# A change to a kernel

A Trainium2 kernel in raw Bass. Each change is traced through the code before it is run; then its result is given, and at the end why.

## The inputs

From the reference program:

~~~python
kernel_name = 'mk_vit_tower_postln_d1_tok_img256_r4_6442ec'
~~~

The reference program's inputs, by name, type and shape:

~~~text
x: float32 [32, 1, 224, 224]
L0_tok_W: float32 [64, 49]
L0_tok_b: float32 [64]
L0_tok_pos: float32 [1, 1024, 64]
L0_attn_Wq: float32 [64, 64]
L0_attn_bq: float32 [64]
L0_attn_Wk: float32 [64, 64]
L0_attn_bk: float32 [64]
L0_attn_Wv: float32 [64, 64]
L0_attn_bv: float32 [64]
L0_attn_Wo: float32 [64, 64]
L0_attn_bo: float32 [64]
L0_ffn_gate_w: float32 [64, 8]
L0_ffn_gate_b: float32 [8]
L0_ffn_w1: float32 [8, 64, 256]
L0_ffn_b1: float32 [8, 256]
L0_ffn_w2: float32 [8, 256, 64]
L0_ffn_b2: float32 [8, 64]
~~~

## The kernel

This version passes the check below. Parts that the changes do not touch are left out, as marked.

~~~python
from contextlib import ExitStack
import numpy as np
import concourse.bass as bass
from concourse import mybir
F32 = mybir.dt.float32
F32R = mybir.dt.float32r
BF16 = mybir.dt.bfloat16
U32 = mybir.dt.uint32
ALU = mybir.AluOpType
ACT = mybir.ActivationFunctionType
AX = mybir.AxisListType
NB = 32
S = 1024
D = 64
PATCH = 49
P = 128
NT = S // P
T = NB * S
E = 8
FF = 256
CAP = -(-5 * T // (4 * E))
EPS = 1e-5
FAR = float(1 << 20)
FMAX = 3.4028235e38
ROW = D + 2
KTOK = D + 1 + PATCH
KA = D + 1
CG = D + E
GH = CG + 2
GP = D - 1 + GH
GT = CG + 1
HALF = 512
HB = FF // P
W1C = FF + 1
W2C = HB * D + HB
UNIT = 256
UT = UNIT // P
PAIRS = 2
CT = PAIRS * UT
REGION = T + UNIT
DUMMY = E * REGION
SLOTS = DUMMY + UNIT
BIG = float(1 << 19)
PACK = 1 << 19
NC = (NB * S // UNIT + E) // 4
HOST = [*range(6, NB + 1)]
INSIDE = len(HOST)
def image_of(c):
    if c < INSIDE:
        return (HOST[c] - 3) // 2 * 2
    for n in (NB - 4, NB - 2):
        if c < n - 1:
            return n
    return NB - 1
IMAGE = [image_of(c) for c in range(NC)]
TABLES = sorted(set(IMAGE))
TAKEN = [4 * IMAGE.count(n) for n in TABLES]
STARTS = [sum(TAKEN[:i]) for i in range(len(TABLES))]
UNITS = sum(TAKEN)
LEFT = max(TAKEN)
LAST = IMAGE.index(NB - 1)
NBUF = 3
NOUT = 4
WIDE = (P, P, 1, E, E, NT, E, E * E, LEFT, E, E + 1)
DEEP = (KTOK, D, D, D, E, 1, KA)
def build(nc, x, posT, wqk, wide, deep, w1, w2, out):
    slots = nc.dram_tensor("slots", (SLOTS, ROW), F32, kind="Internal").ap()
    with ExitStack() as ctx:
        def sb(name, shape, dt=F32):
            return ctx.enter_context(nc.sbuf_tensor(name, shape, dt))
        def ps(name, shape):
            return ctx.enter_context(nc.psum_tensor(name, shape, F32))
        def sem(name):
            return ctx.enter_context(nc.semaphore(name))
        def views(tile, widths):
            at, parts = 0, []
            for w in widths:
                parts.append(tile[:, at:at + w])
                at += w
            return parts
# ... lines 81 to 185 left out
        b_rs = sb("b_rs", [P, NT])
        b_o = sb("b_o", [P, NOUT, NT, D])
        b_ix = sb("b_ix", [P, NOUT, NT], U32)
        p_misc = ps("p_misc", [P, 2, HALF])
        p_sm = ps("p_sm", [P, 2, HALF])
        p_st = ps("p_st", [P, 2, HALF])
        p_u = ps("p_u", [P, 2, HALF])
        def flat(t):
            return t[:, :, :].rearrange("p a b -> p (a b)")
        def tiles(t, w):
            return t[:, :, 0:4 * w].rearrange("p a (t c) -> p a t c", c=w)
        def four(ap):
            return ap.rearrange("p (a t) c -> p a t c", a=2)
        def per_token(ap, n):
            return ap.unsqueeze(2).broadcast_to([P, NT, n])
        def per_column_e(ap, n):
            return ap.unsqueeze(1).broadcast_to([P, n, E])
        def per_column(ap, n):
            return ap.unsqueeze(1).broadcast_to([P, NT, n])
        def unit_rows(at):
            return slots[bass.ds(at, UNIT), :].rearrange("(p j) w -> p j w", j=UT)
        out_rows = out.rearrange("b s d -> (b s) d")
        turned = tiles(p_misc, GT)
        p_pos = p_sm[:, 1, 0:NT * E].rearrange("p (j e) -> p j e", e=E)
        p_cnt = p_sm[:, 1, NT * E:NT * E + E]
        def banks(c):
            if c < INSIDE:
                return p_misc[:, 0, :], (p_misc, p_misc), p_misc[:, 0, :]
            return p_st[:, 0, :], (p_misc, p_u), p_sm[:, 0, :]
        def back_place(c):
            return p_misc[:, 1, :] if c < INSIDE and HOST[c] < NB else p_st[:, 1, :]
        def turned_back(c):
            return back_place(c).rearrange("p (j u d) -> p u j d", j=CT, d=D)
        w_loaded = sem("w_loaded")
        x_loaded = [sem(f"x_loaded{i}") for i in range(2)]
        spread_qk = [sem(f"spread_qk{i}") for i in range(3)]
        spread_r = [sem(f"spread_r{i}") for i in range(2)]
        free_stored = sem("free_stored")
        table_step = sem("table_step")
        table_ready = sem("table_ready")
        scattered = [sem(f"scattered{i}") for i in range(2)]
        const_set = sem("const_set")
        pool_set = sem("pool_set")
        setup_v = sem("setup_v")
        setup_p = sem("setup_p")
        raw_loaded = sem("raw_loaded")
        xh_ready = sem("xh_ready")
        xl_ready = sem("xl_ready")
        qk_done = sem("qk_done")
        hi_ready = sem("hi_ready")
        lo_ready = sem("lo_ready")
        v_done = sem("v_done")
        v_ready = sem("v_ready")
        sm_done = sem("sm_done")
        max_done = sem("max_done")
        mt_done = sem("mt_done")
        shift_ready = sem("shift_ready")
        st_done = sem("st_done")
        exp_done = sem("exp_done")
        pv_done = sem("pv_done")
        u_ready = sem("u_ready")
        turn_done = sem("turn_done")
        tail_v = sem("tail_v")
        t_ready = sem("t_ready")
        tail_g = sem("tail_g")
        uc_ready = sem("uc_ready")
        sq_ready = sem("sq_ready")
        vs_ready = sem("vs_ready")
        rstd_ready = sem("rstd_ready")
        gap_ready = sem("gap_ready")
        ex_ready = sem("ex_ready")
        oh_ready = sem("oh_ready")
        pos_done = sem("pos_done")
        pos_read = sem("pos_read")
        prob_ready = sem("prob_ready")
        c_loaded = [sem(f"c_loaded{i}") for i in range(NBUF)]
        b_x_ready = sem("b_x_ready")
        b_t_done = sem("b_t_done")
        b_xT_ready = sem("b_xT_ready")
        b_h_done = sem("b_h_done")
        b_relu = sem("b_relu")
        b_y_done = sem("b_y_done")
        b_yT_ready = sem("b_yT_ready")
        b_back_done = sem("b_back_done")
        b_p_ready = sem("b_p_ready")
        b_clip_ready = sem("b_clip_ready")
        b_n_ready = sem("b_n_ready")
        b_num_ready = sem("b_num_ready")
        b_u_ready = sem("b_u_ready")
        b_mu_ready = sem("b_mu_ready")
        b_mm_ready = sem("b_mm_ready")
        b_c_ready = sem("b_c_ready")
        b_sq_ready = sem("b_sq_ready")
        b_vs_ready = sem("b_vs_ready")
        b_sd_ready = sem("b_sd_ready")
        b_rs_ready = sem("b_rs_ready")
        b_o_ready = sem("b_o_ready")
        b_scattered = [sem(f"b_scattered{i}") for i in range(NOUT)]
        set_link = sem("set_link")
        pool_step = sem("pool_step")
        POOL_SET = 2
        GS = 13
        NW = 5
        def of_parity(n, p, per):
            return (per // 2) * n + per - (per // 2) * p
        def run_windows(step, rounds):
            for b in range(-2, NB + 2):
                step(b, b % 6, lambda k: (b + k) // 3, lambda k: 0 <= b + k < NB)
            order = [chunk_of(NB - 1), chunk_of(NB), *range(INSIDE, LAST), None, None, *range(LAST, NC), None, None]
            rounds(zip(order[2:], order[1:], order))
        def chunk_of(b):
            return HOST.index(b) if b in HOST else None
        def max_place(n, j):
            return p_st if isinstance(n, int) and n == 0 and j % 2 else p_sm
        def after(eng, s, value):
            if not isinstance(value, int) or value > 0:
                eng.wait_ge(s, value)
        def wait_apart(eng, s, value):
            if not isinstance(value, int):
                value = eng.lower_val(value)
                eng.wait_ge(w_loaded, 16 * NW)
            if not isinstance(value, int) or value > 0:
                eng.wait_ge(s, value)
        block = ctx.enter_context(nc.Block())
        @block.sync
        def _(sp):
            for dst, src in ((c_deep[:, :], deep), (w_qk[:, :], wqk), (c_wide[:, :], wide),
                             (xt[0:D, 0, :], posT), (xt[0:D, 1, :], posT)):
                sp.dma_start(dst, src).then_inc(w_loaded, 16)
            for p in range(2):
                sp.dma_start(xt[KA:KTOK, p, :], x[p, :, :]).then_inc(x_loaded[p], 16)
            sp.dma_start(xr[KA:KTOK, :], x[1, :, :]).then_inc(raw_loaded, 16)
            def store_free_rows():
                sp.wait_ge(pool_set, POOL_SET)
                for e in range(E + 1):
                    sp.dma_start(unit_rows(e * REGION), free[:, :, :]).then_inc(free_stored, 16)
            def load_patches(n, p):
                sp.wait_ge(v_done, 2 * n - 2)
                sp.wait_ge(w_loaded, 16 * NW)
                sp.dma_start(xt[KA:KTOK, p, :], x[n, :, :]).then_inc(x_loaded[p], 16)
            def load_chunk(c):
                r = c % NBUF
                sp.wait_ge(table_ready, TABLES.index(IMAGE[c]) + 1)
                at, e = [], []
                for u in range(2 * PAIRS):
                    named = sp.value_load(tab[0:1, 2 * PAIRS * c + u:2 * PAIRS * c + u + 1], min_val=0,
                                          max_val=PACK * (E - 1) + DUMMY)
                    at.append((named & (PACK - 1)).with_bounds(min_val=0, max_val=DUMMY))
                    e.append((named >> 19).with_bounds(min_val=0, max_val=E - 1))
                if c == 0:
                    sp.wait_ge(free_stored, 16 * (E + 1))
                for p in range(2):
                    sp.wait_ge(scattered[p], 16 * NT * ((IMAGE[c] + 2 - p) // 2))
                if c >= NBUF:
                    sp.wait_ge(b_u_ready, c - NBUF + 1)
                    sp.wait_ge(b_yT_ready, c - NBUF + 1)
                for k in range(2 * PAIRS):
                    v, u = k // 2, k % 2
                    t = slice(v * UT, (v + 1) * UT)
                    sp.dma_start(b_in[:, r, u, t, :], unit_rows(at[k])).then_inc(c_loaded[r], 16)
                    sp.dma_start(b_w1[u * D:(u + 1) * D, r, v, :],
                                 w1[bass.ds(e[k], 1), :, :].rearrange("a k f -> (a k) f")).then_inc(c_loaded[r], 16)
                    sp.dma_start(b_w2[:, r, v, u, :], w2[bass.ds(e[k], 1), :, :].rearrange("a k f -> (a k) f"))\
                        .then_inc(c_loaded[r], 16)
            def step(b, c, third, has):
                par, tri = c % 2, (c + 2) % 3
                if b == 2:
                    store_free_rows()
                if has(2):
                    made, used = sp.lower_val(b + 3), sp.lower_val(NT * b)
                    sp.wait_ge(hi_ready, made)
                    sp.wait_ge(lo_ready, made)
                    if has(-1):
                        sp.wait_ge(st_done, used)
                    for dst, src in ((mQ[tri][0:D, :], hi[par][0:D, :]), (mQ[tri][D:P, :], hi[par][0:D, :]),
                                     (sK[tri][0:D, :], hi[par][D:P, :]), (sK[tri][D:P, :], lo[par][D:P, :])):
                        sp.dma_start(dst.bitcast(F32), src.bitcast(F32)).then_inc(spread_qk[tri], 16)
                if has(4):
                    sp.wait_ge(xl_ready, b + 4)
                    sp.wait_ge(w_loaded, 16 * NW)
                    sp.dma_start(xr[KA:KTOK, :], x[b + 4, :, :]).then_inc(raw_loaded, 16)
                if chunk_of(b + 1) is not None:
                    load_chunk(chunk_of(b + 1))
                if has(3) and has(0):
                    load_patches(b + 3, 1 - par)
                if has(2):
                    if has(0):
                        sp.wait_ge(st_done, NT * b + NT)
                    for dst, src in ((mR[par][0:D, :], lo[par][0:D, :]), (sR[par][0:D, :], hi[par][D:P, :])):
                        sp.dma_start(dst.bitcast(F32), src.bitcast(F32)).then_inc(spread_r[par], 16)
                if has(3) and has(1) and not has(0):
                    load_patches(b + 3, 1 - par)
            def rounds(alone):
                for c in range(INSIDE, NC):
                    load_chunk(c)
            run_windows(step, rounds)
            for r in range(NOUT):
                sp.wait_ge(b_scattered[r], 16 * NT * len(range(r, NC, NOUT)))
        @block.tensor
        def _(pe):
            pe.wait_ge(w_loaded, 16 * NW)
            pe.wait_ge(setup_v, 1)
            pe.matmul(p_misc[0:D, 0, 0:D], w_v[:, :], w_oTp[:, :], start=True, stop=True)
            pe.matmul(p_misc[0:D, 1, 0:E], c_centre[:, :], w_g[:, :], start=True, stop=True)
            pe.matmul(p_sm[0:D, 0, 0:1], w_oTp[:, :], w_bv[:, :], start=True, stop=True)\
                .then_inc(setup_p, 1)
            pe.wait_ge(setup_v, 2)
            pe.matmul(p_st[0:KA, 0, 0:CG], w_bl[:, :], w_cg[:, :], start=True, stop=True)
            pe.matmul(p_st[:, 1, 0:CG], w_lj[:, :], w_cg[:, :], start=True, stop=True)\
                .then_inc(setup_p, 1)
            pe.matmul(p_u[0:KTOK, 0, 0:2 * D], w_e[:, :], w_qk[:, :], start=True, stop=True)
            pe.wait_ge(setup_v, 3)
            pe.matmul(p_u[0:KTOK, 1, 0:GP], w_e[:, :], w_all[:, :], start=True, stop=True)\
                .then_inc(setup_p, 1)
            pe.wait_ge(setup_v, 4)
            def qk_product(n, p):
                pe.wait_ge(xl_ready, n + 1)
                if isinstance(n, int) and n == 1:
                    pe.wait_ge(lo_ready, 1)
                after(pe, v_ready, 2 * n - 2)
                if chunk_of(n - 3) is not None:
                    pe.wait_ge(b_yT_ready, chunk_of(n - 3) + 1)
                for w, part in ((w_qkh, xh), (w_qkh, xl), (w_qkl, xh)):
                    for a in range(2):
                        last = pe.matmul(p_misc[:, a, :], w[:, :], part[0:KTOK, a * HALF:(a + 1) * HALF],
                                         start=(w is w_qkh and part is xh), stop=(w is w_qkl))
                last.then_inc(qk_done, 1)
            def project(n, p, r, qk_next):
                if r == 0:
                    pe.wait_ge(x_loaded[p], of_parity(n, p, 16))
                    if qk_next:
                        pe.wait_ge(lo_ready, n + 2)
                    after(pe, t_ready, n - 1)
                    if chunk_of(n - 1) is not None:
                        pe.wait_ge(b_xT_ready, chunk_of(n - 1) + 1)
                    if chunk_of(n - 2) is not None:
                        pe.wait_ge(b_p_ready, chunk_of(n - 2) + 1)
                else:
                    pe.wait_ge(v_ready, 2 * n + 1)
                    if chunk_of(n - 1) is not None:
                        pe.wait_ge(b_relu, HB * (chunk_of(n - 1) + 1))
                for j in range(4):
                    t = 4 * r + j
                    last = pe.matmul(p_misc[:, j // 2, (j % 2) * GP:(j % 2 + 1) * GP],
                                     xt[0:KTOK, p, t * P:(t + 1) * P], w_px[:, :], start=True, stop=True)
                last.then_inc(v_done, 1)
            def max_scores(n, t, nth, j):
                if j == 0:
                    pe.wait_ge(spread_qk[t], 64 * nth + 64)
                    after(pe, shift_ready, n)
                    after(pe, pos_read, n - 2)
                after(pe, max_done, j - 1 if isinstance(n, int) and n == 0 else NT * n + j)
                for a, keys in ((0, sK[t]), (1, hi[n % 2])):
                    h = slice(a * D, (a + 1) * D)
                    last = pe.matmul(max_place(n, j)[:, a, :], mQ[t][h, j * P:(j + 1) * P],
                                     keys[h, a * HALF:(a + 1) * HALF], start=True, stop=True)
                last.then_inc(sm_done, 1)
            def max_turn(n, p):
                wait_apart(pe, max_done, NT * n + NT)
                pe.transpose(p_sm[0:NT, 0, 0:P], mx[:, p, :], c_id[:, :]).then_inc(mt_done, 1)
            def scores(n, p, t, k):
                if k == 0:
                    pe.wait_ge(spread_r[p], of_parity(n, p, 32))
                    pe.wait_ge(shift_ready, n + 1)
                after(pe, exp_done, NT * n + k)
                for a in range(2):
                    pe.matmul(p_st[:, a, :], sK[t][:, k * P:(k + 1) * P],
                              mQ[t][:, a * HALF:(a + 1) * HALF], start=True, stop=False)
                for a in range(2):
                    last = pe.matmul(p_st[:, a, :], sR[p][0:D + NT, k * P:(k + 1) * P],
                                     mR[p][0:D + NT, a * HALF:(a + 1) * HALF], start=False, stop=True)
                last.then_inc(st_done, 1)
            def weighted_sum(n, p, r, halves=(0, 1)):
                if r == 0:
                    pe.wait_ge(v_ready, 2 * n + 2)
                    after(pe, u_ready, n)
                pe.wait_ge(exp_done, NT * n + 2 * r + 2)
                for a in halves:
                    for k in (2 * r, 2 * r + 1):
# ... lines 465 to 470 left out
            def turn_sums(n, qk_next):
                pe.wait_ge(u_ready, n + 1)
                if qk_next:
                    pe.wait_ge(lo_ready, n + 4)
                else:
                    after(pe, v_ready, 2 * min(n + 2, NB))
                    if chunk_of(n) is not None:
                        pe.wait_ge(b_yT_ready, chunk_of(n) + 1)
                for j in range(NT):
                    last = pe.matmul(p_misc[:, j // 4, (j % 4) * GT:(j % 4 + 1) * GT],
                                     uu[:, j * P:(j + 1) * P], w_j[:, :], start=True, stop=True)
                last.then_inc(turn_done, 1)
            def rows_turn(c):
# ... lines 484 to 486 left out
                if c < INSIDE:
                    pe.wait_ge(t_ready, min(HOST[c], NB))
                elif c == INSIDE:
                    pe.wait_ge(exp_done, NT * NB)
                else:
                    pe.wait_ge(b_xT_ready, c)
                for j in range(CT):
                    last = pe.transpose(banks(c)[0][:, j * P:(j + 1) * P], b_x[:, j, :], c_id[:, :])
                last.then_inc(b_t_done, 1)
            def turn_back(c):
                place = back_place(c)
                pe.wait_ge(b_yT_ready, c + 1)
                if c >= 1:
                    pe.wait_ge(b_p_ready, c)
                for j in range(CT):
                    last = pe.transpose(place[:, j * P:(j + 1) * P], b_yT[:, j // UT, j % UT * P:(j % UT + 1) * P], c_id[:, :])
                last.then_inc(b_back_done, 1)
            def up(c, f):
                r, place = c % NBUF, banks(c)[1][f]
                if f == 0:
                    pe.wait_ge(b_xT_ready, c + 1)
                    if c < INSIDE:
                        pe.wait_ge(v_ready, min(2 * (HOST[c] + 1) + 1, 2 * NB))
                        after(pe, b_p_ready, c)
                    elif c == INSIDE:
                        pe.wait_ge(t_ready, NB)
                if c < INSIDE and f == 1:
# ... lines 514 to 524 left out
            def down(c):
                r, place = c % NBUF, banks(c)[2]
                pe.wait_ge(b_relu, HB * (c + 1))
                if c < INSIDE:
                    pe.wait_ge(v_ready, min(2 * (HOST[c] + 1) + 2, 2 * NB))
                elif c == INSIDE:
                    pe.wait_ge(shift_ready, NB)
                if c >= 1:
# ... lines 533 to 540 left out
            def positions(n):
                pe.wait_ge(oh_ready, n + 1)
                after(pe, tail_g, GS * n)
                pe.wait_ge(max_done, NT * min(n + 3, NB) if isinstance(n, int) else NT * n + 3 * NT)
                if n in TABLES:
                    pe.matmul(p_cnt, ones16[:, :], acc[:, :], start=True, stop=False)
                    pe.matmul(p_cnt, ones16[:, :], ohs[:, :], start=False, stop=True)
                pe.matmul(p_pos, ones16[:, :], per_column(acc[:, :], E), start=True, stop=False)
                for j in range(NT):
                    pe.matmul(p_pos[:, j:NT, :], id16[:, :],
                              oh[:, j, :].unsqueeze(1).broadcast_to([P, NT - j, E]),
                              start=False, stop=False, skip_group_check=j > 0)
                pe.matmul(p_pos, strict16[:, :], per_column(ohs[:, :], E), start=False, stop=True)\
                    .then_inc(pos_done, 1)
            def step(b, c, third, has):
                par = c % 2
                q = 1 - par
                if has(0):
                    max_turn(b, par)
                if has(-2):
                    positions(b - 2)
                if has(2):
                    qk_product(b + 2, par)
                for k in range(NT):
                    if has(0):
                        scores(b, par, c % 3, k)
                    if has(-1):
                        if k == 0:
                            weighted_sum(b - 1, q, 3)
                        if k == 1:
                            turn_sums(b - 1, has(2))
                    if k == 2 and has(0):
                        weighted_sum(b, par, 0, (0,))
                    m, back = chunk_of(b), chunk_of(b - 1)
                    if m is not None and k == 2:
                        rows_turn(m)
                    if back is not None and b <= NB and k == 2:
                        pe.wait_ge(t_ready, min(b, NB))
                        turn_back(back)
                    if m is not None and k in (4, 5):
                        up(m, k - 4)
                    if m is not None and k == 7:
                        down(m)
                    if has(1):
                        max_scores(b + 1, (c + 1) % 3, third(1), k)
                        if k in (3, 6):
                            project(b + 1, q, k // 6, has(2))
                    if has(0):
                        if k == 2:
                            weighted_sum(b, par, 0, (1,))
                        if k in (4, 5):
                            weighted_sum(b, par, 1, (k - 4,))
                        if k == 7:
                            weighted_sum(b, par, 2)
            def rounds(alone):
                for c, back, _ in alone:
                    if c is not None:
                        rows_turn(c)
                    if back is not None:
                        if back == INSIDE - 1:
                            pe.wait_ge(exp_done, NT * NB)
                        turn_back(back)
                    if c is not None:
                        up(c, 0)
                        up(c, 1)
                        down(c)
            run_windows(step, rounds)
        @block.scalar
        def _(act):
# ... lines 610 to 614 left out
            def qk_high(n, p, t, nth):
                act.wait_ge(qk_done, n + 1)
                if not isinstance(n, int) or n >= 2:
                    act.wait_ge(spread_qk[t], 64 * nth + 64)
                    act.wait_ge(spread_r[p], of_parity(n - 2, p, 32))
                    act.wait_ge(sm_done, NT * n - NT)
                act.activation(hi[p][:, :], flat(p_misc), ACT.Copy).then_inc(hi_ready, 1)
            def split_high(n):
                act.wait_ge(raw_loaded, 16 * n)
                act.wait_ge(qk_done, n)
                act.activation(xh[D:KTOK, :], xr[D:KTOK, :], ACT.Copy).then_inc(xh_ready, 1)
# ... lines 626 to 636 left out
            def exponent(n, k):
                act.wait_ge(st_done, NT * n + k + 1)
                after(act, pv_done, 4 * n + k // 2 - 1)
                act.activation(pT[k % 4][:, :], flat(p_st), ACT.Exp).then_inc(exp_done, 1)
            def u_copy(n):
                act.wait_ge(pv_done, 4 * n + 4)
                after(act, turn_done, n)
                act.activation(uu[:, :], flat(p_u), ACT.Copy).then_inc(u_ready, 1)
            def square(n):
                act.wait_ge(uc_ready, n + 1)
                after(act, vs_ready, n)
                act.activation(sq[:, :, :], uc[:, :, 0:D], ACT.Square).then_inc(sq_ready, 1)
            def gate_exp(n):
                act.wait_ge(gap_ready, n + 1)
                after(act, prob_ready, n)
                act.activation(ex[:, :, :], ld[:, :, :], ACT.Exp).then_inc(ex_ready, 1)
            def rows_beside(c):
                r = c % NBUF
                act.wait_ge(c_loaded[r], 96 * PAIRS * (c // NBUF + 1))
                if c >= 1:
                    act.wait_ge(b_t_done, c)
                act.activation(b_x[:, :, :].rearrange("p j (u d) -> p u j d", d=D), b_in[:, r, :, :, 0:D], ACT.Copy)\
                    .then_inc(b_x_ready, 1)
            def xT_copy(c):
                act.wait_ge(b_t_done, c + 1)
                if c >= 1:
                    act.wait_ge(b_h_done, HB * c)
                act.activation(b_xT[:, :, :].rearrange("p v r -> p (v r)"), banks(c)[0], ACT.Copy)\
                    .then_inc(b_xT_ready, 1)
# ... lines 666 to 675 left out
            def sums_copy(c):
                r = c % NBUF
                act.wait_ge(b_y_done, c + 1)
                if c >= 1:
                    act.wait_ge(b_back_done, c)
                act.activation(b_yT[:, 0, :], banks(c)[2][:, 0:UNIT], ACT.Identity, bias=b_w1[:, r, 0, FF:W1C])
                act.activation(b_yT[:, 1, :], banks(c)[2][:, UNIT:2 * UNIT], ACT.Identity,
                               bias=b_w1[:, r, 1, FF:W1C]).then_inc(b_yT_ready, 1)
            def squares(c):
                act.wait_ge(b_c_ready, c + 1)
                if c >= 1:
                    act.wait_ge(b_vs_ready, c)
                act.activation(b_sq[:, :, :], b_c[:, :, :], ACT.Square).then_inc(b_sq_ready, 1)
            def deviation(c):
                act.wait_ge(b_vs_ready, c + 1)
                if c >= 1:
                    act.wait_ge(b_rs_ready, c)
                act.activation(b_sd[:, :], b_vs[:, :], ACT.Sqrt, bias=b_eps[:, 0:1], scale=1.0 / D)\
                    .then_inc(b_sd_ready, 1)
            def step(b, c, third, has):
                par = c % 2
                q = 1 - par
                m, back, done = chunk_of(b), chunk_of(b - 1), chunk_of(b - 2)
                if has(2):
                    qk_high(b + 2, par, c % 3, third(0))
                if m is not None:
                    rows_beside(m)
                for k in range(NT):
                    if k == 1 and has(-1):
                        u_copy(b - 1)
                    if k == 1 and has(3):
                        split_high(b + 3)
                    if done is not None and b <= NB and k == 2:
                        deviation(done)
                    if has(0):
                        exponent(b, k)
                    if m is not None and k == 2:
                        xT_copy(m)
                    if m is not None and k in (4, 5):
                        rectify(m, k - 4)
                    if k == 3 and has(-1):
                        square(b - 1)
                    if k == 7 and has(-1):
                        gate_exp(b - 1)
                    if k in (3, 6) and has(1):
                        v_copy(b + 1, q, k // 6)
                if m is not None:
                    sums_copy(m)
                if back is not None and b <= NB:
                    squares(back)
            def rounds(alone):
                for c, back, done in alone:
                    if done is not None:
                        deviation(done)
                    if c is not None:
                        rows_beside(c)
                        xT_copy(c)
                        rectify(c, 0)
                        rectify(c, 1)
                        sums_copy(c)
                    if back is not None:
                        squares(back)
            run_windows(step, rounds)
        @block.vector
        def _(dve):
            links = [1]
            def link(ins):
                links[0] += 1
                ins.then_inc(set_link, 1)
                dve.wait_ge(set_link, links[0])
# ... lines 746 to 790 left out
            def split_low(n):
                dve.wait_ge(xh_ready, n + 1)
                dve.wait_ge(qk_done, n)
                dve.tensor_tensor(xl[D:KTOK, :], xr[D:KTOK, :], xh[D:KTOK, :].bitcast(F32), ALU.subtract)\
                    .then_inc(xl_ready, 1)
            def qk_low(n, p, t, nth):
                dve.wait_ge(hi_ready, n + 1)
                if not isinstance(n, int) or n >= 2:
                    dve.wait_ge(spread_qk[t], 64 * nth + 64)
                    dve.wait_ge(spread_r[p], of_parity(n - 2, p, 32))
                dve.tensor_tensor(lo[p][:, :], flat(p_misc), hi[p][:, :].bitcast(F32), ALU.subtract)\
                    .then_inc(lo_ready, 1)
            def row_max(n, p, j):
                dve.wait_ge(sm_done, NT * n + j + 1)
                if j == 0:
                    after(dve, mt_done, n - 1)
                dve.tensor_reduce(mx[:, p, j:j + 1], flat(max_place(n, j)), AX.X, ALU.max).then_inc(max_done, 1)
            def shift(n, p):
                dve.wait_ge(mt_done, n + 1)
                after(dve, st_done, NT * n - NT)
                dve.tensor_tensor(
                    mR[p][D:D + NT, :].rearrange("p (b c) -> p b c", c=P),
                    p_sm[0:NT, 0, 0:P].unsqueeze(1).broadcast_to([NT, NT, P]),
                    c_neg[:, :].unsqueeze(2).broadcast_to([NT, NT, P]), ALU.mult).then_inc(shift_ready, 1)
            TS = 3
            def attend(n, p):
                def step(i, ins):
                    ins.then_inc(tail_v, 1)
                    dve.wait_ge(tail_v, TS * n + i)
# ... lines 820 to 829 left out
            def sum_squares(n):
                dve.wait_ge(sq_ready, n + 1)
                after(dve, rstd_ready, n)
                dve.tensor_reduce(vs[:, :], sq[:, :, :], AX.X, ALU.add).then_inc(vs_ready, 1)
            def gate_step(n, i, ins):
                ins.then_inc(tail_g, 1)
                dve.wait_ge(tail_g, GS * n + i)
            def gate_logits(n):
                dve.wait_ge(rstd_ready, n + 1)
                gate_step(n, 1, dve.tensor_tensor(lg[:, :, :], uc[:, :, D:CG],
                                                  per_token(rstd[:, :], E), ALU.mult))
                gate_step(n, 2, dve.tensor_tensor(lb[:, :, :], lg[:, :, :],
                                                  per_column(c_gb[:, :], E), ALU.add))
                gate_step(n, 3, dve.tensor_reduce(lm[:, :], lb[:, :, :], AX.X, ALU.max))
            def gate_gaps(n):
                after(dve, ex_ready, n)
                dve.tensor_tensor(ld[:, :, :], lb[:, :, :], per_token(lm[:, :], E), ALU.subtract)\
                    .then_inc(gap_ready, 1)
                dve.wait_ge(gap_ready, n + 1)
                gate_step(n, 4, dve.scalar_tensor_tensor(
                    out=pri[:, :, :], in0=ld[:, :, :], scalar=0.0, in1=per_column(c_desc[:, :], E),
                    op0=ALU.is_equal, op1=ALU.mult))
                gate_step(n, 5, dve.tensor_reduce(pm[:, :], pri[:, :, :], AX.X, ALU.max))
            def gate_choice(n):
                gate_step(n, 6, dve.tensor_tensor(oh[:, :, :], pri[:, :, :], per_token(pm[:, :], E),
                                                  ALU.is_equal))
                with nc.allow_low_precision("counts up to 8"):
                    dve.tensor_reduce(ohs[:, :], oh[:, :, :].rearrange("p j e -> p e j"), AX.X, ALU.add)\
                        .then_inc(oh_ready, 1)
            def probability(n, p):
                dve.wait_ge(ex_ready, n + 1)
                gate_step(n, 7, dve.tensor_reduce(se[:, :], ex[:, :, :], AX.X, ALU.add))
                dve.reciprocal(pr[:, :], se[:, :])
            steps = [0]
            def table(ins):
                steps[0] += 1
                ins.then_inc(table_step, 1)
                dve.wait_ge(table_step, steps[0])
            def count_rows():
                table(dve.tensor_tensor(t_cnt[:, :], p_cnt, c_base[:, :], ALU.add))
            def full_units(n):
                last = n == TABLES[-1]
                if last:
                    table(dve.tensor_scalar(t_up[:, :], t_cnt[:, :], float(UNIT - 1), None, ALU.add))
                ends = t_up if last else t_cnt
                table(dve.tensor_scalar(t_f[:, :], ends[:, :], -UNIT, None, ALU.bitwise_and))
                table(dve.tensor_tensor(t_av[:, :], t_f[:, :], c_next[:, 0:E], ALU.subtract))
                if last:
                    table(dve.tensor_tensor(t_s[:, 0:E], t_cnt[:, :], t_av[:, :], ALU.subtract))
                table(dve.tensor_tensor(t_cum[:, :, :], per_column_e(t_av[:, :], E),
                                        c_tri[:, :].rearrange("p (a b) -> p a b", b=E), ALU.mult))
                table(dve.tensor_reduce(t_c[:, :], t_cum[:, :, :], AX.X, ALU.add))
            def unit_experts(n):
                k = TAKEN[TABLES.index(n)]
                table(dve.tensor_tensor(t_ge[:, 0:k, :], c_unit[:, 0:k].unsqueeze(2).broadcast_to([P, k, E]),
                                        per_column_e(t_c[:, :], k), ALU.is_ge))
                table(dve.tensor_reduce(t_e[:, 0:k], t_ge[:, 0:k, :], AX.X, ALU.add))
                table(dve.tensor_scalar(t_ex[:, 0:k], t_e[:, 0:k], float(E - 1), None, ALU.min))
            def unit_places(n):
                i = TABLES.index(n)
                k, at = TAKEN[i], STARTS[i]
                begin, end = (t_s, t_cnt) if n == TABLES[-1] else (c_next, t_f)
                table(dve.tensor_tensor(t_da[:, :], begin[:, 1:E + 1], end[:, :], ALU.subtract))
                table(dve.tensor_tensor(t_rd[:, 0:k, :], t_ge[:, 0:k, :], per_column_e(t_da[:, :], k), ALU.mult))
                table(dve.tensor_reduce(t_r[:, 0:k], t_rd[:, 0:k, :], AX.X, ALU.add))
                table(dve.scalar_tensor_tensor(out=t_rb[:, 0:k], in0=t_r[:, 0:k], scalar=begin[:, 0:1],
                                               in1=c_unit[:, 0:k], op0=ALU.add, op1=ALU.add))
                table(dve.tensor_scalar(t_rc[:, 0:k], t_rb[:, 0:k], float(DUMMY), None, ALU.min))
                dve.scalar_tensor_tensor(out=tab[:, at:at + k], in0=t_ex[:, 0:k], scalar=float(PACK),
                                         in1=t_rc[:, 0:k], op0=ALU.mult, op1=ALU.add).then_inc(table_ready, 1)
            def take_units(n):
                rows_taken = float(UNIT * TAKEN[TABLES.index(n)])
                table(dve.tensor_tensor(t_l[:, :], t_c[:, :], t_av[:, :], ALU.subtract))
                table(dve.tensor_scalar(t_m[:, :], t_c[:, :], rows_taken, None, ALU.min))
                table(dve.scalar_tensor_tensor(out=t_x[:, :], in0=t_l[:, :], scalar=rows_taken, in1=t_m[:, :],
                                               op0=ALU.min, op1=ALU.subtract))
                table(dve.tensor_tensor(c_next[:, 0:E], c_next[:, 0:E], t_x[:, :], ALU.subtract))
            def slot_index(n, p):
                dve.wait_ge(pos_done, n + 1)
                if n in TABLES:
                    count_rows()
                gate_step(n, 8, dve.scalar_tensor_tensor(out=kp[:, :, :], in0=p_pos, scalar=float(CAP),
                                                         in1=oh[:, :, :], op0=ALU.is_le, op1=ALU.mult))
                dve.tensor_tensor(pa[:, :, :], p_pos, per_column(c_slot0[:, :], E), ALU.add)\
                    .then_inc(pos_read, 1)
                dve.wait_ge(pos_read, n + 1)
                gate_step(n, 9, dve.tensor_tensor(pc[:, :, :], pa[:, :, :], oh[:, :, :], ALU.mult))
                gate_step(n, 10, dve.tensor_reduce(si[:, :], pc[:, :, :], AX.X, ALU.add))
                gate_step(n, 11, dve.tensor_reduce(kept[:, :], kp[:, :, :], AX.X, ALU.add))
                after(dve, scattered[p], of_parity(n - 2, p, 16 * NT) if n >= 2 else 0)
                dve.tensor_tensor(rows[:, p, :, D], kept[:, :], pr[:, :], ALU.mult).then_inc(prob_ready, 1)
                gate_step(n, 12, dve.tensor_copy(idx[:, p, :], si[:, :]))
                with nc.allow_low_precision("counts up to 256"):
                    gate_step(n, 13, dve.tensor_tensor(acc[:, :], acc[:, :], ohs[:, :], ALU.add))
            def weigh(c):
                r = c % NBUF
                dve.wait_ge(b_back_done, c + 1)
                if c >= 1:
                    dve.wait_ge(b_num_ready, c)
                dve.tensor_tensor(b_p[:, :, :].rearrange("p (u j) d -> p u j d", u=2), turned_back(c),
                                  b_in[:, r, :, :, D].unsqueeze(3).broadcast_to([P, 2, CT, D]), ALU.mult)\
                    .then_inc(b_p_ready, 1)
            def finite(c):
                dve.wait_ge(b_p_ready, c + 1)
                dve.tensor_scalar(b_fin[:, :, :], b_p[:, :, :], 0.0, 0.0, ALU.mult, ALU.is_equal)
                dve.tensor_scalar(b_pos[:, :, :], b_p[:, :, :], 0.0, 1e4, ALU.max, ALU.min)
            def to_numbers(c):
                if c >= 1:
                    dve.wait_ge(b_u_ready, c)
                dve.tensor_scalar(b_neg[:, :, :], b_p[:, :, :], 0.0, -1e4, ALU.min, ALU.max)\
                    .then_inc(b_clip_ready, 1)
                dve.wait_ge(b_clip_ready, c + 1)
                dve.tensor_tensor(b_n[:, :, :], b_pos[:, :, :], b_neg[:, :, :], ALU.add).then_inc(b_n_ready, 1)
                dve.wait_ge(b_n_ready, c + 1)
                dve.copy_predicated(b_n[:, :, :], b_fin[:, :, :], b_p[:, :, :]).then_inc(b_num_ready, 1)
            def residual_sum(c):
                r, o = c % NBUF, c % NOUT
                dve.wait_ge(b_num_ready, c + 1)
                if c >= NOUT:
                    dve.wait_ge(b_scattered[o], 16 * NT * (c // NOUT))
                dve.tensor_copy(b_ix[:, o, :].rearrange("p (u j) -> p u j", u=2), b_in[:, r, :, :, D + 1])
                dve.tensor_tensor(b_u[:, :, :].rearrange("p (u j) d -> p u j d", u=2),
                                  b_n[:, :, :].rearrange("p (u j) d -> p u j d", u=2), b_in[:, r, :, :, 0:D], ALU.add)\
                    .then_inc(b_u_ready, 1)
                dve.wait_ge(b_u_ready, c + 1)
                dve.tensor_reduce(b_mu[:, :], b_u[:, :, :], AX.X, ALU.add).then_inc(b_mu_ready, 1)
            def centre(c):
                dve.wait_ge(b_mu_ready, c + 1)
                dve.tensor_scalar(b_mm[:, :], b_mu[:, :], 1.0 / D, None, ALU.mult).then_inc(b_mm_ready, 1)
                dve.wait_ge(b_mm_ready, c + 1)
                if c >= 1:
                    dve.wait_ge(b_o_ready, c)
                dve.tensor_tensor(b_c[:, :, :], b_u[:, :, :], per_token(b_mm[:, :], D), ALU.subtract)\
                    .then_inc(b_c_ready, 1)
            def sum_of_squares(c):
                dve.wait_ge(b_sq_ready, c + 1)
                if c >= 1:
                    dve.wait_ge(b_sd_ready, c)
                dve.tensor_reduce(b_vs[:, :], b_sq[:, :, :], AX.X, ALU.add).then_inc(b_vs_ready, 1)
            def scaled(c):
                dve.wait_ge(b_sd_ready, c + 1)
                dve.reciprocal(b_rs[:, :], b_sd[:, :]).then_inc(b_rs_ready, 1)
                dve.wait_ge(b_rs_ready, c + 1)
                dve.tensor_tensor(b_o[:, c % NOUT, :, :], b_c[:, :, :], per_token(b_rs[:, :], D), ALU.mult)\
                    .then_inc(b_o_ready, 1)
            def step(b, c, third, has):
                par = c % 2
                q = 1 - par
                m, back, done = [chunk_of(b - i) if b <= NB else None for i in range(3)]
                inside = m is not None or back is not None
                if has(0):
                    shift(b, par)
                if has(-2):
                    probability(b - 2, par)
                    slot_index(b - 2, par)
                if has(2):
                    qk_low(b + 2, par, c % 3, third(0))
                for j in range(NT):
                    if j == 1 and inside and has(-1):
                        attend(b - 1, q)
                    if back is not None and j == 2:
                        weigh(back)
                    if has(1):
                        row_max(b + 1, q, j)
                    if j == 1 and not inside and has(-1):
                        attend(b - 1, q)
                    if b - 2 in TABLES[:-1]:
                        if j == 1:
                            full_units(b - 2)
                        if j == 2:
                            unit_experts(b - 2)
                        if j == 3:
                            unit_places(b - 2)
                        if j == 4:
                            take_units(b - 2)
                    if j == 0 and has(3):
                        split_low(b + 3)
                    if has(-1):
                        if j == 3:
                            sum_squares(b - 1)
                        if j == 5:
                            gate_logits(b - 1)
                        if j == 6:
                            gate_gaps(b - 1)
                        if j == 7:
                            gate_choice(b - 1)
                    if done is not None:
                        if j == 0:
                            sum_of_squares(done)
                        if j == 2:
                            scaled(done)
                    if back is not None:
                        if j == 3:
                            finite(back)
                        if j == 4:
                            to_numbers(back)
                        if j == 5:
                            residual_sum(back)
                        if j == 6:
                            centre(back)
                if b - 2 == TABLES[-1]:
                    full_units(b - 2)
                    unit_experts(b - 2)
                    unit_places(b - 2)
            def rounds(alone):
                for c, back, done in alone:
                    if done is not None:
                        sum_of_squares(done)
                    if back is not None:
                        weigh(back)
                        finite(back)
                    if done is not None:
                        scaled(done)
                    if back is not None:
                        to_numbers(back)
                        residual_sum(back)
                        centre(back)
            run_windows(step, rounds)
        @block.gpsimd
        def _(pool):
            pool.memset(free[:, :, :], 0.0).then_inc(pool_set, 1)
            pool.wait_ge(pool_set, 1)
            pool.memset(free[:, :, D + 1:ROW], FAR).then_inc(pool_set, 1)
            pool.wait_ge(w_loaded, 16 * NW)
            pool.wait_ge(const_set, 2)
            for p in range(2):
                pool.tensor_scalar(rows[:, p, :, D + 1], c_tok[:, :], float((p - 2) * S), None, ALU.add)\
                    .then_inc(pool_set, 1)
            pool.wait_ge(pool_set, 4)
            PS = 2
            def residual(n, p):
                wait_apart(pool, t_ready, n + 1)
                wait_apart(pool, v_ready, 2 * n + 2)
                wait_apart(pool, oh_ready, n)
                wait_apart(pool, sq_ready, n)
                pool.tensor_tensor(uc[:, :, :], tt[:, :, :], hh[:, p, :, 0:CG], ALU.add)\
                    .then_inc(uc_ready, 1)
            def counted(n, i, ins):
                ins.then_inc(pool_step, 1)
                wait_apart(pool, pool_step, PS * n + i)
            def norm_root(n):
                wait_apart(pool, vs_ready, n + 1)
                counted(n, 1, pool.tensor_scalar(ve[:, :], vs[:, :], 1.0 / D, EPS, ALU.mult, ALU.add))
                pool.tensor_tensor(rstd[:, :], ve[:, :], c_half[:, :], ALU.pow).then_inc(rstd_ready, 1)
            def norm_rows(n, p):
                pool.wait_ge(rstd_ready, n + 1)
                if n >= 2:
                    pool.wait_ge(scattered[p], of_parity(n - 2, p, 16 * NT))
                pool.tensor_tensor(rows[:, p, :, 0:D], uc[:, :, 0:D], per_token(rstd[:, :], D), ALU.mult)
                counted(n, 2, pool.tensor_scalar(rows[:, p, :, D + 1], rows[:, p, :, D + 1], float(2 * S), None,
                                                 ALU.add))
            def scatter(n, p, tiles):
                if 0 in tiles:
                    wait_apart(pool, prob_ready, n + 1)
                    wait_apart(pool, tail_g, GS * n + GS)
                    wait_apart(pool, pool_step, PS * n + 2)
                for j in tiles:
                    pool.indirect_dma_start(slots, bass.IndirectOffsetOnAxis(ap=idx[:, p, j:j + 1], axis=0),
                                            rows[:, p, j, :], None, bounds_check=SLOTS - 1,
                                            oob_is_err=False).then_inc(scattered[p], 16)
            def spread_out(c, tiles=range(NT)):
                o = c % NOUT
                pool.wait_ge(b_o_ready, c + 1)
                if c == LAST and 0 in tiles:
                    for i in range(NOUT):
                        pool.wait_ge(b_scattered[i], 16 * NT * len(range(i, LAST, NOUT)))
                for j in tiles:
                    pool.indirect_dma_start(out_rows, bass.IndirectOffsetOnAxis(ap=b_ix[:, o, j:j + 1], axis=0),
                                            b_o[:, o, j, :], None, bounds_check=T - 1,
                                            oob_is_err=False).then_inc(b_scattered[o], 16)
            def step(b, c, third, has):
                par = c % 2
                full = has(0)
                done = chunk_of(b - 2) if full else chunk_of(NB - 2) if b == NB + 1 else None
                if full and done is not None:
                    scatter(b - 2, par, range(4))
                    residual(b - 1, 1 - par)
                    scatter(b - 2, par, range(4, NT))
                    norm_root(b - 1)
                    spread_out(done, range(5))
                    norm_rows(b - 1, 1 - par)
                    spread_out(done, range(5, NT))
                    return
                if has(-2):
                    scatter(b - 2, par, range(6 if full else 4))
                if has(-1):
                    residual(b - 1, 1 - par)
                if has(-2):
                    scatter(b - 2, par, range(6, NT) if full else range(4, 6))
                if has(-1):
                    norm_root(b - 1)
                    norm_rows(b - 1, 1 - par)
                if has(-2) and not full:
                    scatter(b - 2, par, range(6, NT))
                if done is not None:
                    spread_out(done)
            def rounds(alone):
                for c, back, done in alone:
                    if done is not None:
                        spread_out(done)
            run_windows(step, rounds)
_INS = ["x", "posT", "wqk", "wide", "deep", "w1", "w2"]
def kernel(x, L0_tok_W, L0_tok_b, L0_tok_pos, L0_attn_Wq, L0_attn_bq, L0_attn_Wk, L0_attn_bk, L0_attn_Wv,
           L0_attn_bv, L0_attn_Wo, L0_attn_bo, L0_ffn_gate_w, L0_ffn_gate_b, L0_ffn_w1, L0_ffn_b1,
           L0_ffn_w2, L0_ffn_b2):
    import concourse.bacc as bacc
    from concourse.bass_utils import run_bass_kernel_spmd
    n = 32
    f = np.float32
    def columns(a):
        return a.reshape(*a.shape[:-1], P, NT).swapaxes(-1, -2).reshape(a.shape)
    patches = np.asarray(x).reshape(NB, n, 7, n, 7).transpose(0, 2, 4, 1, 3).reshape(NB, PATCH, S)
    wq, wk = np.asarray(L0_attn_Wq), np.asarray(L0_attn_Wk)
    up = np.concatenate([np.asarray(L0_ffn_w1), np.asarray(L0_ffn_b2)[:, :, None]], axis=2)
    down = np.asarray(L0_ffn_w2).reshape(E, HB, P, D).transpose(0, 2, 1, 3).reshape(E, P, HB * D)
    bias1 = np.asarray(L0_ffn_b1).reshape(E, HB, P).transpose(0, 2, 1)
    def all_rows(a):
        a = np.asarray(a, f).reshape(-1)
        return np.broadcast_to(a, (P, a.size))
    first = REGION * np.arange(E) + UNIT
    sumcol = np.zeros((P, 1), f)
    sumcol[[D - 1, P - 1]] = 1
    arrays = {
        "x": columns(patches),
        "posT": columns(np.asarray(L0_tok_pos)[0].T),
        "wqk": np.concatenate([np.concatenate([wq.T, wk.T], axis=1),
                               np.concatenate([np.asarray(L0_attn_bq), np.asarray(L0_attn_bk)])[None]]),
        "w1": up,
        "w2": np.concatenate([down, bias1], axis=2),
        "wide": np.concatenate([
            np.eye(P, dtype=f), np.triu(np.ones((P, P), f), 1), sumcol,
            np.broadcast_to(np.arange(E, 0, -1, dtype=f), (P, E)),
            all_rows(first - 1),
            np.arange(S, dtype=f).reshape(P, NT),
            np.broadcast_to(np.asarray(L0_ffn_gate_b), (P, E)),
            all_rows(np.tril(np.ones((E, E)))), all_rows(UNIT * np.arange(LEFT)),
            all_rows(first), all_rows([*first, BIG])], axis=1),
        "deep": np.concatenate([
            np.eye(D, dtype=f), np.asarray(L0_tok_b)[:, None], np.asarray(L0_tok_W),
            np.eye(D, dtype=f) - f(1 / D), np.asarray(L0_attn_Wv), np.asarray(L0_attn_Wo).T,
            np.asarray(L0_ffn_gate_w), np.asarray(L0_attn_bv)[:, None],
            np.eye(D, dtype=f), np.asarray(L0_attn_bo)[:, None]], axis=1),
    }
    nc = bacc.Bacc("TRN2", target_bir_lowering=False, num_devices=1)
    args, given = [], {}
    for name in _INS:
        a = np.ascontiguousarray(arrays[name])
        given[f"in_{name}"] = a
        args.append(nc.dram_tensor(f"in_{name}", a.shape, mybir.dt.from_np(a.dtype), kind="ExternalInput").ap())
    out = nc.dram_tensor("out_0", (NB, S, D), F32, kind="ExternalOutput").ap()
    build(nc, *args, out)
    r = run_bass_kernel_spmd(nc, [given], core_ids=[0])
    return r.results[0]["out_0"]
~~~

## The check

Each version is built for the chip and then run in the instruction-level simulator with its race detector on. The run must end, and the outputs must be finite and agree with the reference within bounds. A version can fail by a data race, a semaphore race, a deadlock, NaN or inf, wrong values, a read of memory that it has not written, or a refusal by the build. The simulator fills memory that was never written with NaN and refuses most reads of bytes that still belong to an earlier tile. The race detector takes semaphore waits and drains, with what follows from them, as order. Queue order serves between TensorE's matmuls and transposes, except in the row-tile case below; on another engine it does not order a compute instruction's write after an earlier compute instruction's read, whatever the distance. It also counts as data races, when nothing orders them, two engines on one PSUM bank and 32-partition quadrant, reads included; two matmuls from different row tiles of one tiling mode into one bank and quadrant; and two Pool instructions in which different Q7 cores both read or both write the same 16 partitions, the cores being counted from each operand's start partition. A wait on an engine's compute instruction covers its earlier compute instructions. Most reads of SBUF or PSUM bytes last written under another tensor's name are refused, padding included.

## Change 1, to the kernel above

~~~diff
--- before.py
+++ after.py
@@ -1087,6 +1087,8 @@
                     pool.indirect_dma_start(slots, bass.IndirectOffsetOnAxis(ap=idx[:, p, j:j + 1], axis=0),
                                             rows[:, p, j, :], None, bounds_check=SLOTS - 1,
                                             oob_is_err=False).then_inc(scattered[p], 16)
+            def landed(c, n):
+                pool.wait_ge(b_scattered[c % NOUT], 16 * (NT * (c // NOUT) + n))
             def spread_out(c, tiles=range(NT)):
                 o = c % NOUT
                 pool.wait_ge(b_o_ready, c + 1)
@@ -1126,7 +1128,14 @@
             def rounds(alone):
                 for c, back, done in alone:
                     if done is not None:
-                        spread_out(done)
+                        for j in range(0, NT, 2):
+                            if j > 4:
+                                landed(done, j - 4)
+                            elif j < 4:
+                                landed(done - 1, NT + j - 4)
+                            else:
+                                landed(done - 1, NT)
+                            spread_out(done, range(j, j + 2))
             run_windows(step, rounds)
 _INS = ["x", "posT", "wqk", "wide", "deep", "w1", "w2"]
 def kernel(x, L0_tok_W, L0_tok_b, L0_tok_pos, L0_attn_Wq, L0_attn_bq, L0_attn_Wk, L0_attn_bk, L0_attn_Wv,
~~~

### Trace

1. Hunks.
   - Hunk 1 adds `landed(c, n)`: a Pool wait on `b_scattered[c % NOUT]` for `16 * (NT * (c // NOUT) + n)`.
   - Hunk 2 replaces `spread_out(done)` in Pool `rounds` by four calls of two tiles each, with a `landed` wait before each. Buffers `b_o`, `b_ix`, `out_rows` and the increments stay. No shape, bank or allocation changes.

2. Constants. `HOST` is 6..32, so `INSIDE` = 27. `NC` = (128 + 8) // 4 = 34. `image_of` gives 30 for c = 27, 28 and 31 for c = 29..33, so `LAST` = 29. `order` is 25, 26, 27, 28, None, None, 29, 30, 31, 32, 33, None, None. The third zip member gives `done` = 25..28, two None, then 29..33.

3. Does `done - 1` always name a chunk that Pool has already issued? At `b == NB + 1`, `step` takes `chunk_of(NB - 2)` = 24 and runs `spread_out(24)`. So `landed(24, ...)` at `done` = 25 has its increments ahead of it. At `done` = 29 the predecessor is 28, issued two None entries before. Closed by `done = chunk_of(b - 2) if full else chunk_of(NB - 2) if b == NB + 1 else None`.

4. Can a new wait never be met? First trip, `done` = 25, j = 0: `landed(24, 4)` asks semaphore 0 for 16 * (48 + 4) = 832. Chunks 0, 4, ..., 24 give 7 * 8 * 16 = 896. j = 2 asks 864 and j = 4 asks 896. j = 6 calls `landed(25, 2)`, asking semaphore 1 for 16 * (48 + 2) = 800; before it, 48 earlier scatters and tiles 0..5 of chunk 25 are issued, 864 in all. The last trip, `done` = 33, j = 6, asks semaphore 1 for 16 * (64 + 2) = 1056, with 1120 issued. Every target is below or equal to what was issued, and the DMAs depend on nothing later on Pool. No deadlock.

5. Is the tile coverage unchanged? j = 0, 2, 4, 6 with `range(j, j + 2)` covers 0..7 once. `spread_out` waits `b_o_ready` each time, a repeated satisfied threshold. At c = 29 only the first call has `0 in tiles`, so the full `LAST` waits run once, before any row of chunk 29. Data order is kept.

6. Which increments meet each new wait? For `landed(25, 2)`: six `indirect_dma_start` calls of chunk 25 have been issued, each with `.then_inc(b_scattered[o], 16)` on the same semaphore. Chunk 21 shares semaphore 1, and its increments up to 768 are settled by DVE's `dve.wait_ge(b_scattered[o], 16 * NT * (c // NOUT))` in `residual_sum(25)`, which leads to `b_o_ready`. So 768 to 800 must come out of six transfers in flight. Are those six ordered among themselves? The Trainium skill's DMA page says each participating engine posts its own +1 as it finishes, that completion is not ordered through a queue, and that two in-flight DMAs sharing a semaphore let a threshold pass before the intended one has landed. The count 800 may therefore be tiles 0 and 1, or a mix of parts of all six. This suspicion stays open: no line orders them.

7. Is it met even earlier? `landed(24, 4)` waits for 832 when all eight scatters of chunk 24 have been issued back to back by `spread_out(24)`, with targets 784 to 896. Before that wait Pool has nothing that proves any of them landed. Four of eight in any combination can meet it. The same holds for 864. Only j = 4, target 896, is a full count.

8. How do other DMA waits compare? `c_loaded` waits 96 * PAIRS = 192 = 12 DMAs of 16, `spread_qk` 64 = four DMAs, `w_loaded` 16 * NW, and `scattered` and `b_scattered` multiples of 16 * NT. Each such threshold takes the whole group issued on its semaphore, and reuse comes only after that group: `norm_rows` waits on `scattered[p]` before the next image of that parity. A full count can be met in one way. The new thresholds stop inside a group, a different case.

9. Do the partial waits guard data, giving a data race instead? They protect nothing: `b_o` and `b_ix` reuse is guarded by DVE's full wait, and the final SP wait takes every increment. No new access to memory appears, so values and data ordering hold. What remains is the ambiguity of the wait itself.

10. Weighing. Deadlock, out-of-range and wrong values closed in steps 3, 4, 5 and 9. The partial waits at 832, 864 and 800 can be met by different increments, since no line orders these DMAs. The forecast is a semaphore race, first at `landed(24, 4)` on `b_scattered[0]`. A pass would need the detector to count same-queue scatters as completing in order, which the skill denies.

Verdict before the run: it fails with a semaphore race (chance of passing: 17 in 100).

### Result

The version failed with a semaphore race.

~~~text
SemaphoreRace: Pool (I-18985) waits for semaphore $171 b_scattered0 >= 832, which can be met by Pool (I-18962) (incremented it to 784), Pool (I-18965) (incremented it to 800), Pool (I-18968) (incremented it to 816), Pool (I-18971) (incremented it to 832) and also by Pool (I-18974) (incremented it to 848), Pool (I-18977) (incremented it to 864), Pool (I-18980) (incremented it to 880), Pool (I-18983) (incremented it to 896): on hardware the wait may pass after either.
~~~

## Trying a fix

Steps 6 and 7 found it: `landed(24, 4)` is the wait for 832 on `b_scattered0`, with chunk 24's eight increments, 784 to 896, unordered. The 864 and 800 targets share it. Each pair of tiles needs its own semaphore, so `landed` can name pairs by full counts.

~~~diff
--- before.py
+++ after.py
@@ -281,5 +281,5 @@
         b_rs_ready = sem("b_rs_ready")
         b_o_ready = sem("b_o_ready")
-        b_scattered = [sem(f"b_scattered{i}") for i in range(NOUT)]
+        b_scattered = [[sem(f"b_scattered{i}_{q}") for q in range(NT // 2)] for i in range(NOUT)]
         set_link = sem("set_link")
         pool_step = sem("pool_step")
@@ -287,4 +287,7 @@
         GS = 13
         NW = 5
+        def wait_written(eng, o, chunks):
+            for q in range(NT // 2):
+                eng.wait_ge(b_scattered[o][q], 32 * chunks)
         def of_parity(n, p, per):
             return (per // 2) * n + per - (per // 2) * p
@@ -381,5 +384,5 @@
             run_windows(step, rounds)
             for r in range(NOUT):
-                sp.wait_ge(b_scattered[r], 16 * NT * len(range(r, NC, NOUT)))
+                wait_written(sp, r, len(range(r, NC, NOUT)))
         @block.tensor
         def _(pe):
@@ -947,5 +950,5 @@
                 dve.wait_ge(b_num_ready, c + 1)
                 if c >= NOUT:
-                    dve.wait_ge(b_scattered[o], 16 * NT * (c // NOUT))
+                    wait_written(dve, o, c // NOUT)
                 dve.tensor_copy(b_ix[:, o, :].rearrange("p (u j) -> p u j", u=2), b_in[:, r, :, :, D + 1])
                 dve.tensor_tensor(b_u[:, :, :].rearrange("p (u j) d -> p u j d", u=2),
@@ -1089,5 +1092,6 @@
                                             oob_is_err=False).then_inc(scattered[p], 16)
             def landed(c, n):
-                pool.wait_ge(b_scattered[c % NOUT], 16 * (NT * (c // NOUT) + n))
+                for q in range(n // 2):
+                    pool.wait_ge(b_scattered[c % NOUT][q], 32 * (c // NOUT + 1))
             def spread_out(c, tiles=range(NT)):
                 o = c % NOUT
@@ -1095,9 +1099,9 @@
                 if c == LAST and 0 in tiles:
                     for i in range(NOUT):
-                        pool.wait_ge(b_scattered[i], 16 * NT * len(range(i, LAST, NOUT)))
+                        wait_written(pool, i, len(range(i, LAST, NOUT)))
                 for j in tiles:
                     pool.indirect_dma_start(out_rows, bass.IndirectOffsetOnAxis(ap=b_ix[:, o, j:j + 1], axis=0),
                                             b_o[:, o, j, :], None, bounds_check=T - 1,
-                                            oob_is_err=False).then_inc(b_scattered[o], 16)
+                                            oob_is_err=False).then_inc(b_scattered[o][j // 2], 16)
             def step(b, c, third, has):
                 par = c % 2
~~~

Every wait on a pair's semaphore now asks for all increments issued on it so far, 32 per chunk, and the next ones are issued after the wait. `landed(24, 4)` asks 224 of pairs 0 and 1, exactly what chunks 0 to 24 give. The full waits on SP, DVE and Pool cover all four pairs. The new risks are 12 more semaphores against the 256 on the core, of which some are reserved, and a use of `b_scattered` in left-out lines; both look small. Chance of passing: 91 in 100.

The patched version passed the check.

The pass confirms that no wait in the version as patched races or deadlocks; it was not run on a chip. The patch cures the fault: each of the up to four waits in `landed` now names one pair. It gives up 12 more semaphores and adds waits; the change's pacing loop stays whole. No other printed wait stops inside a group.

## Why change 1 failed

The rule comes from the message, and the Trainium skill's DMA page agrees: where several DMAs in flight share a semaphore and nothing orders their increments, a threshold below their full count does not tell which of them have landed. Before the change, each wait on `b_scattered` took whole chunks of 16 * NT.

On a chip the wait could pass early, but it only throttles issue: DVE's full wait in `residual_sum` guards `b_o` and `b_ix`, the `LAST` waits guard the output rows, and SP waits for everything at the end. From the code, only the checker objects; no chip run is shown.

The trace in hindsight. The forecast was right, and steps 6 and 7, which decided it, hold. The recount holds for 832, 864, 896, 800 and 1056. The message bears out step 7 at 832. It does not report the later waits at 864 and 800, but the same rule closes the doubt of step 6: increments already issued, and ordered neither after the wait nor after those it counts, race with it. No step rested on left-out lines.

To carry over. When a wait is added on a semaphore shared by several DMAs in flight, check every increment that the threshold does not count: it must be ordered after the wait, or after the increments that the wait counts. A threshold inside a group of unordered DMAs meets neither condition. A full count of what has been issued, with the next increments issued after the wait, meets the first.
